# A change to a kernel

A Trainium2 kernel in raw Bass. Each change is traced through the code before it is run; then its result is given, and at the end why.

## The inputs

The reference program's inputs, by name, type and shape:

~~~text
L0_attn_x: float32 [1, 4096, 256]
L0_attn_ln_w: float32 [256]
L0_attn_ln_b: float32 [256]
L0_attn_W_in: float32 [256, 768]
L0_attn_conv_w: float32 [384, 3]
L0_attn_A: float32 [16, 16]
L0_attn_Bm: float32 [16, 384]
L0_attn_Cm: float32 [384, 16]
L0_attn_W_out: float32 [384, 256]
L0_ffn_sim_matrix: float32 [256, 16]
L0_ffn_gates: float32 [16]
L0_ffn_q_proj: float32 [16, 256, 128]
L0_ffn_k_proj: float32 [16, 256, 128]
L0_ffn_v_proj: float32 [16, 256, 128]
L0_ffn_o_proj: float32 [16, 128, 256]
L0_c: float32 [1, 256]
L0_wmod: float32 [256, 1536]
~~~

## The kernel

This version passes the check below. Parts that the changes do not touch are left out, as marked.

~~~python
from contextlib import ExitStack
import concourse.bass as bass
from concourse import mybir
F32 = mybir.dt.float32
F32R = mybir.dt.float32r
ALU = mybir.AluOpType
ACT = mybir.ActivationFunctionType
AX_X = mybir.AxisListType.X
def adaln_block_kernel(nc, x, ln_w, ln_b, w_in, conv_w, a_mat, a_mat_t, bm_t, cm_t, w_out,
                       sim, gates, q_proj, k_proj, v_proj, o_proj, cond, wmod, out):
    P = 128
    N, C = x.shape
    KC = C // P
    INNER = w_in.shape[1] // 2
    FI = INNER // P
    S = a_mat.shape[0]
    TAPS = conv_w.shape[1]
    E, _, H = q_proj.shape
    BT = 512
    TT = BT // P
    NB = N // BT
# ... lines 22 to 27 left out
    GT = BT * S // P
    SCAN = BT.bit_length() - 1
# ... lines 30 to 37 left out
    def upto(i, p, per, k=0):
        return i * (2 * per) + (p * per + k)
    def wait(eng, sem, value):
        if not isinstance(value, int) or value > 0:
            eng.wait_ge(sem, value)
    class Link:
        def __init__(self, eng, sem, per):
            self.eng, self.sem, self.per, self.n, self.base = eng, sem, per, 0, 0
        def block(self, i, p):
            assert self.n in (0, self.per), (self.sem, self.n)
            self.n, self.base = 0, upto(i, p, self.per)
        def done(self, ins):
            ins.then_inc(self.sem, 1)
            self.n += 1
        def wait(self):
            self.eng.wait_ge(self.sem, self.base + self.n)
# ... lines 54 to 64 left out
    with ExitStack() as whole:
# ... lines 66 to 69 left out
        def sem(name):
            return whole.enter_context(nc.semaphore(name))
# ... lines 72 to 75 left out
        modv = sb("modv", [P, 6, C])
# ... lines 77 to 79 left out
        ps = whole.enter_context(nc.psum_tensor("ps", [P, 8, 512], F32))
        memory = sb("memory", [P, 11 * C * TT + 768])
# ... lines 82 to 99 left out
        xt = carve([TT, C])
        hb = carve([TT, C])
        sg = carve([FI, BT])
        n2 = carve([TT, C], at=2 * X2_COLS)
        ht = carve([KC, BT], at=3 * X2_COLS)
        h2 = carve([TT, C])
        x2 = carve([TT, C])
        gy = carve([FI, BT])
        h2t = carve([KC, BT])
        wmod_at = taken[0]
        data = carve([FI, BT + TAPS - 1])
        cv = carve([FI, BT])
        wmod_ld = carve([KC, 6 * C], at=wmod_at)
# ... lines 113 to 116 left out
        powers_t = carve([2, P], at=6 * X2_COLS + FI * BT)
# ... lines 118 to 135 left out
        powers = sb("powers", [P, SCAN, pad + P])
# ... lines 137 to 144 left out
        wout = sb("wout", [P, FI, C])
# ... lines 146 to 151 left out
        cw = sb("cw", [P, FI, TAPS])
        bmt = sb("bmt", [P, FI, S])
        bst = sb("bst", [P, 3, TT, 6])
        mv = sb("mv", [P, 3, TT, 2])
        var_eps = sb("var_eps", [P, 3, TT])
        rs = sb("rs", [P, 3, TT])
# ... lines 158 to 160 left out
        carry = sb("carry", [P, 1])
# ... lines 162 to 188 left out
        pool_const = sem("pool_const")
        sig_ready = sem("sig_ready")
        win_hi_ready = sem("win_hi_ready")
# ... lines 192 to 197 stand in the diff
        parts_ready = sem("parts_ready")
        colnorm_mm = sem("colnorm_mm")
        col_ss = sem("col_ss")
# ... lines 201 to 204 left out
        mv_ready = sem("mv_ready")
# ... lines 206 to 208 left out
        ht_ready = sem("ht_ready")
        ht_lo_ready = sem("ht_lo_ready")
        proj_mm = sem("proj_mm")
        proj_evac = sem("proj_evac")
        conv_link = sem("conv_link")
# ... lines 214 to 216 left out
        u_ready = sem("u_ready")
        r_ready = sem("r_ready")
# ... lines 219 to 234 left out
        x2_ready = sem("x2_ready")
        h2_ready = sem("h2_ready")
        pool_b = sem("pool_b")
        mv2_ready = sem("mv2_ready")
        rs2_ready = sem("rs2_ready")
        sumsq_ready = sem("sumsq_ready")
        inv_norm_ready = sem("inv_norm_ready")
        h2_transposed = sem("h2_transposed")
# ... lines 243 to 260 left out
        max_red = sem("max_red")
        h_scaled = sem("h_scaled")
        win_free = sem("win_free")
# ... lines 264 to 278 stand in the diff
        def apart(eng):
            eng.sem_inc(carriers, 1)
        def pw_m(k, shift=0):
            return powers[:, k, pad - S * shift:pad - S * shift + P]
        with nc.Block() as block:
            @block.sync
            def _(sp):
                xv = tok_view(x)
                sp.dma_start(xt, xv[:, 0:TT, :]).then_inc(x_in, 16)
                cm_rows = [(cm_ld[n * S:(n + 1) * S, :], cm_t) for n in range(3)]
                params = [
# ... lines 290 to 295 left out
                    (sig_gates[:], gates.rearrange("(a e) -> a e", a=1).to_broadcast([P, E])),
                    (cw[:], conv_w.rearrange("(f p) j -> p f j", p=P)),
                    (bmt[:], bm_t.rearrange("(f p) s -> p f s", p=P)),
                    (wout[:], w_out.rearrange("(f p) n -> p f n", p=P)),
                ] + cm_rows
                assert len(params) == N_PARAMS
                for dst, src in params:
                    sp.dma_start(dst, src).then_inc(params_in, 16)
# ... lines 304 to 330 left out
                def x2_store(i, p):
                    sp.wait_ge(x2_ready, upto(i, p, 1, 1))
                    sp.dma_start(tok_view(x2_dram)[:, tiles(i, p, 0, TT), :], x2).then_inc(x2_out, 16)
                def x_load(i, p):
                    sp.wait_ge(r_ready, upto(i, p, 1, 0))
                    sp.dma_start(xt, xv[:, tiles(i, p, 0, TT), :]).then_inc(x_in, 16)
# ... lines 337 to 351 left out
                def slot(i, p, ahead):
                    if ahead >= 2:
                        x_load(i + 1, p)
                    if ahead >= 1:
                        states_round(*following(i, p))
                        x2_store(*following(i, p))
                    if ahead >= 2:
                        scan_load(i + 1, p)
                    if ahead == 0:
                        for g in range(NB):
                            if g == 0:
# ... lines 363 to 367 left out
                                sp.wait_ge(u_ready, NB)
# ... lines 369 to 384 left out
            def _(pool):
# ... lines 386 to 399 left out
                link_a, link_b = Link(pool, pool_a, POOL_A), Link(pool, pool_b, POOL_B)
                def inv_std(i, p, n):
                    pool.wait_ge(mv_ready, upto(i, p, 2, n + 1))
                    link_a.done(nc.gpsimd.tensor_tensor(var_eps[:, n], mv[:, n, :, 1], eps[:], ALU.add))
                    link_a.wait()
                    nc.gpsimd.tensor_tensor(rs[:, n], var_eps[:, n], minus_half[:], ALU.pow).then_inc(rs_ready, 1)
# ... lines 406 to 409 left out
                def low_hidden(i, p):
                    pool.wait_ge(ht_ready, upto(i, p, 1, 1))
                    nc.gpsimd.tensor_tensor(xt_lo[1 - p], ht, xt_hi[1 - p].bitcast(F32), ALU.subtract
                                            ).then_inc(ht_lo_ready, 1)
                def second_norm(i, p):
                    link_b.block(i, p)
                    pool.wait_ge(mv2_ready, upto(i, p, 1, 1))
                    link_b.done(nc.gpsimd.tensor_tensor(var_eps[:, 2], mv[:, 2, :, 1], eps[:], ALU.add))
                    link_b.wait()
                    nc.gpsimd.tensor_tensor(rs[:, 2], var_eps[:, 2], minus_half[:], ALU.pow).then_inc(rs2_ready, 1)
                def residual(i, p):
                    pool.wait_ge(n2_ready, upto(i, p, 1, 1))
                    ga = modv[:, 2:3, :].to_broadcast([P, TT, C])
                    nc.gpsimd.tensor_tensor(hb, hb, ga, ALU.mult).then_inc(h_scaled, 1)
                    wait(pool, x2_out, upto(i, p, 16, 0))
                    wait(pool, h2_ready, upto(i, p, 1, 0))
                    pool.wait_ge(h_scaled, upto(i, p, 1, 1))
                    nc.gpsimd.tensor_tensor(x2, xt, hb, ALU.add).then_inc(r_ready, 1)
                def conv_out(i, p):
                    pool.wait_ge(csig_ready, upto(i, p, 1, 1))
                    nc.gpsimd.tensor_tensor(sg, sg, cv, ALU.mult).then_inc(u_ready, 1)
                def row_norms(i, p):
                    pool.wait_ge(sumsq_ready, upto(i, p, 1, 1))
                    wait(pool, w_ready, upto(i, p, 1, 0))
                    apart(pool)
                    link_b.done(nc.gpsimd.tensor_scalar(sumsq[:], sumsq[:], 1e-24, None, ALU.max))
# ... lines 436 to 439 left out
                    nc.gpsimd.tensor_tensor(xt_lo[p], h2t, xt_hi[p].bitcast(F32), ALU.subtract
                                            ).then_inc(xlo_ready, 1)
                first_norms(0, 0)
                low_hidden(0, 0)
                pool.wait_ge(win_free, 1)
                residual(0, 0)
                conv_out(0, 0)
                def pieces(ahead, c, a):
                    if ahead >= 2:
                        first_norms(*a)
                    second_norm(*c)
                    if ahead >= 2:
                        low_hidden(*a)
                    row_norms(*c)
                    if ahead >= 2:
                        conv_out(*a)
                        residual(*a)
                pieces(2, (0, 0), (0, 1))
                def slot(i, p, ahead):
                    if ahead:
                        pieces(ahead, following(i, p), (i + 1, p))
                slots(pool, slot)
            @block.scalar
            def _(act):
# ... lines 464 to 466 left out
                nc.scalar.copy(win_hi, win).then_inc(win_hi_ready, 1)
                nc.scalar.copy(cm_parts[:], cm_ld).then_inc(cm_hi_ready, 1)
                act.wait_ge(pool_const, 1)
                nc.scalar.copy(ones_r[:], ones_f[0:1, :])
                def split_w(e0, e1):
                    for e in range(e0, e1):
                        act.wait_ge(w_in_sem[e % 2], 16 * 3 * (e // 2 + 1))
                        nc.scalar.copy(w_hi[:, :, e], wst[:, e % 2]).then_inc(w_hi_ready, 1)
                def hidden(i, p):
                    act.wait_ge(n2_transposed, upto(i, p, 1, 1))
                    wait(act, moe_mm, upto(i, p, STEPS, -2 * STEPS))
                    for k in range(KC):
                        nc.scalar.activation(ht[:, k], ps[:, X1 + k, :], ACT.Identity,
                                             bias=lnb[:, k:k + 1], scale=lnw[:, k:k + 1])
                        ins = nc.scalar.activation(xt_hi[1 - p][:, k], ps[:, X1 + k, :], ACT.Identity,
                                                   bias=lnb[:, k:k + 1], scale=lnw[:, k:k + 1])
# ... lines 483 to 488 stand in the diff
                            "p (f j) -> p f j", f=FI), 0.0)
                    else:
                        nc.scalar.copy(data[:, :, 0:TAPS - 1], data[:, :, BT:BT + TAPS - 1]).then_inc(halo_ready, 1)
                        act.wait_ge(halo_ready, upto(i, p, 1, 0))
                    for f in range(2 * FI):
# ... lines 494 to 500 stand in the diff
                            nc.scalar.activation(gy[:, f - FI], src, ACT.Sigmoid).then_inc(proj_evac, 1)
                def conv_sigmoid(i, p):
# ... lines 503 to 505 left out
                    nc.scalar.activation(sg, cv, ACT.Sigmoid).then_inc(csig_ready, 1)
                def bu_store(i, p):
                    act.wait_ge(bu_mm, upto(i, p, 1, 1))
                    wait(act, bu_out, upto(i, p, 16, 0))
                    nc.scalar.copy(bu[:], ps[0:S, X1, :]).then_inc(bu_ready, 1)
# ... lines 511 to 513 left out
                def row_squares(i, p):
                    act.wait_ge(h2_ready, upto(i, p, 1, 1))
                    wait(act, inv_norm_ready, upto(i, p, 1, 0))
                    wait(act, logits_mm, upto(i, p, 1, 0))
                    for t in range(TT):
                        ins = nc.scalar.activation(h2t[:, t // 2, (t % 2) * C:(t % 2 + 1) * C], h2[:, t], ACT.Square,
                                                   accum_out=sumsq[:, t:t + 1])
                    ins.then_inc(sumsq_ready, 1)
                def x_parts(i, p):
                    act.wait_ge(h2_transposed, upto(i, p, 1, 1))
                    act.wait_ge(sumsq_ready, upto(i, p, 1, 1))
                    src = ps[:, X1:X1 + 2, :]
                    nc.scalar.copy(h2t, src)
                    wait(act, moe_mm, upto(i, p, STEPS, -STEPS))
                    if not (isinstance(i, int) and 2 * i + p == NB - 1):
                        act.wait_ge(proj_mm, upto(i, p, 2 * FI, 4 * FI))
                    nc.scalar.copy(xt_hi[p], src).then_inc(h2t_ready, 1)
# ... lines 531 to 533 left out
                def evacuate(i, p, t):
                    act.wait_ge(qk_mm, upto(i, p, TT, t + 1))
                    wait(act, qk_out[t % 2], upto(i, p, 16 * TT // 2, 16 * (t // 2)))
                    nc.scalar.copy(qk_st[:, t % 2], ps[:, QK_BANK, 0:2 * P].rearrange("p (a n) -> p a n", a=2)
# ... lines 538 to 544 left out
                hidden(0, 0)
                project_out(0, 0, first=True)
                conv_sigmoid(0, 0)
# ... lines 548 to 559 stand in the diff
                        bu_store(*a)
                    exp(*c)
                    tile(2)
                    tile(3)
                pieces(2, (0, 0), (0, 1), lambda t: split_w(4 + 3 * t, 7 + 3 * t))
                def slot(i, p, ahead):
                    if ahead:
                        pieces(ahead, following(i, p), (i + 1, p), lambda t: evacuate(i, p, t))
                    else:
                        act.wait_ge(q_in, 16)
                        act.wait_ge(moe_mm, (NB - 1) * STEPS)
                        nc.scalar.copy(q_hi[:, 0], q_st[:, 0]).then_inc(q_hi_ready, 1)
                        for t in range(TT):
                            for g in (2 * t, 2 * t + 1):
                                if g < NB - 1:
                                    act.wait_ge(kv_in[g], 32)
                                    nc.scalar.copy(k_hi[:, g * BT:(g + 1) * BT], k_t[:, g * BT:(g + 1) * BT]
# ... lines 577 to 583 left out
            def _(dve):
                pre = Link(dve, pre_dve, 0)
                dve.wait_ge(params_in, 16 * N_PARAMS)
                dve.wait_ge(sig_ready, 1)
                pre.done(nc.vector.tensor_tensor(c_sig[:], c_sig[:], c_col[:], ALU.mult))
                pre.wait()
                for k in range(KC):
                    ins = nc.vector.tensor_copy(c_bc[:, k, :], c_sig[:, k:k + 1].to_broadcast([P, P]))
                pre.done(ins)
                pre.done(nc.vector.tensor_tensor(sim_sq[:], simt, simt, ALU.mult))
                dve.wait_ge(a_in, 16 * 2 * NB)
                dve.wait_ge(pool_const, 2)
                for blk in (powers[:, 0, pad:], powers_t[:, 0]):
                    ins = nc.vector.tensor_tensor(blk, blk, ident[:], ALU.add)
# ... lines 598 to 600 left out
                nc.vector.tensor_copy(modv[:, 0], mod_ps[:, 0])
                nc.vector.tensor_scalar(modv[:, 1], mod_ps[:, 1], 1.0, None, ALU.add)
                nc.vector.tensor_copy(modv[:, 3], mod_ps[:, 3])
                nc.vector.tensor_scalar(modv[:, 4], mod_ps[:, 4], 1.0, None, ALU.add)
                for n, g in enumerate((2, 5)):
                    nc.vector.tensor_copy(modv[:, g], mod_ps[:, g])
                    ins = nc.vector.tensor_scalar(g_tmp[:, n], mod_ps[:, g], 0.0, 2.0, ALU.is_ge, ALU.mult)
                pre.done(ins)
                pre.wait()
                for n, g in enumerate((2, 5)):
                    nc.vector.scalar_tensor_tensor(out=modv[:, g], in0=modv[:, g], scalar=-1.0,
                                                   in1=modv[:, g], op0=ALU.mult, op1=ALU.max)
                    ins = nc.vector.tensor_scalar(g_tmp[:, n], g_tmp[:, n], -1.0, None, ALU.add)
                pre.done(ins)
                pre.wait()
                for n, g in enumerate((2, 5)):
                    ins = nc.vector.scalar_tensor_tensor(out=modv[:, g], in0=modv[:, g], scalar=0.25,
                                                         in1=g_tmp[:, n], op0=ALU.max, op1=ALU.mult)
# ... lines 619 to 622 left out
                nc.vector.tensor_tensor(win_lo, win, win_hi.bitcast(F32), ALU.subtract).then_inc(win_free, 1)
                dve.wait_ge(cm_hi_ready, 1)
                third = slice(2 * S, 3 * S)
                nc.vector.tensor_tensor(cm_parts[third, :], cm_ld[third, :], cm_parts[third, :].bitcast(F32),
# ... lines 627 to 633 stand in the diff
                        dve.wait_ge(w_hi_ready, e + 1)
                        tt(w_lo[:, :, e], wst[:, e % 2], w_hi[:, :, e].bitcast(F32), ALU.subtract
                           ).then_inc(w_lo_ready, 1)
                def stats(src, n, chain):
                    for t in range(TT):
                        ins = nc.vector.bn_stats(bst[:, n, t], src[:, t])
                    chain.done(ins)
                    chain.wait()
                    apart(dve)
                    for t in range(TT):
                        ins = nc.vector.bn_aggr(mv[:, n, t], bst[:, n, t])
                    return ins
                def normalize(dst, src, n):
# ... lines 647 to 654 stand in the diff
                        dve.wait_ge(x_in, upto(i, p, 16, 16))
# ... lines 656 to 670 stand in the diff
                        wait(dve, bu_mm, upto(i, p, 1, 0))
                        dve.wait_ge(rs_ready, upto(i, p, 2, 2))
                        normalize(n2, hb, 1).then_inc(n2_ready, 1)
                def conv_piece(j, i, p):
# ... lines 675 to 691 stand in the diff
                def carry_in(i, p):
                    dve.wait_ge(scan_in, upto(i, p, 16, 16))
                    dve.wait_ge(carry_mm, upto(i, p, 1, 0))
                    tt(scan_s[0][0:S, 0:1], scan_s[0][0:S, 0:1], ps[0:S, X0, P:P + 1], ALU.add
                       ).then_inc(carry_added, 1)
                def scan_step(k, i, p):
                    if k == 0 and isinstance(i, int) and i == 0 and p == 0:
                        dve.wait_ge(scan_in, 16)
                    dve.wait_ge(scan_mm, upto(i, p, SCAN, k + 1))
                    tt(scan_s[(k + 1) % 2][:], scan_s[k % 2][:], ps[:, X0, (k % 2) * GT:(k % 2 + 1) * GT], ALU.add
                       ).then_inc(scan_add, 1)
                def state_parts(i, p):
                    dve.wait_ge(scan_add, upto(i, p, SCAN, SCAN))
                    wait(dve, st_out, upto(i, p, 32, 0))
                    nc.vector.tensor_copy(s_parts[:, 0], scan_s[SCAN % 2][:]).then_inc(s_hi_ready, 1)
                    dve.wait_ge(s_hi_ready, upto(i, p, 1, 1))
                    tt(s_parts[:, 1], scan_s[SCAN % 2][:], s_parts[:, 0].bitcast(F32), ALU.subtract
                       ).then_inc(s_parts_ready, 1)
                def gate_times_y(i, p):
                    dve.wait_ge(y_mm, upto(i, p, 1, 1))
                    dve.wait_ge(proj_evac, upto(i, p, 2 * FI, 2 * FI))
                    tt(gy, gy, ps[:, X0:X0 + FI, :], ALU.mult).then_inc(gy_ready, 1)
                def op(ins):
                    more.done(ins)
                out_ps = ps[:, X0:X0 + 2, :].rearrange("p b (t c) -> p (b t) c", c=C)
                def x2_piece(n, i, p):
# ... lines 718 to 750 stand in the diff
                    link = more
                    if n == 0:
                        dve.wait_ge(logits_mm, upto(i, p, 1, 1))
                        dve.wait_ge(inv_norm_ready, upto(i, p, 1, 1))
                        op(tt(lg[:], ps[:, X0, 0:TT * E].rearrange("p (t e) -> p t e", e=E),
                              wide(inv_norm[:].rearrange("p (t a) -> p t a", a=1)), ALU.mult))
                        link.wait()
                        op(tt(lg[:], lg[:], wide(sig_gates[:].rearrange("p (a e) -> p a e", a=1)), ALU.subtract))
                    elif n == 1:
                        link.wait()
                        ts(gated[:], lg[:], 0.0, None, ALU.max)
                        ts(hard[:], lg[:], 0.0, None, ALU.is_gt)
                        op(tr(top[:], lg[:], AX_X, ALU.max))
                        link.wait()
                        op(tr(g_max[:], gated[:], AX_X, ALU.max))
                    elif n == 2:
                        link.wait()
                        tt(shifted[:], gated[:], wide(g_max[:]), ALU.subtract).then_inc(shifted_ready, 1)
                        ts(inactive[:], g_max[:], 0.0, None, ALU.is_le)
                        op(tt(pick[:], lg[:], wide(top[:]), ALU.is_equal))
                        link.wait()
                        op(tt(pick[:], pick[:], rank[:], ALU.mult))
                    elif n == 3:
                        link.wait()
                        op(tr(top[:], pick[:], AX_X, ALU.max))
                        link.wait()
                        op(tt(first_hot[:], rank[:], wide(top[:]), ALU.is_equal))
                    elif n == 4:
                        link.wait()
                        op(nc.vector.scalar_tensor_tensor(out=lg_rest[:], in0=first_hot[:], scalar=-1e30,
                                                          in1=lg[:], op0=ALU.mult, op1=ALU.add))
                        link.wait()
                        op(tr(top[:], lg_rest[:], AX_X, ALU.max))
                    elif n == 5:
                        link.wait()
                        op(tt(pick[:], lg_rest[:], wide(top[:]), ALU.is_equal))
                        link.wait()
                        op(tt(pick[:], pick[:], rank[:], ALU.mult))
                    elif n == 6:
                        link.wait()
                        op(tr(top[:], pick[:], AX_X, ALU.max))
                        link.wait()
                        op(tt(pick[:], rank[:], wide(top[:]), ALU.is_equal))
                    elif n == 7:
                        link.wait()
                        op(tt(pick[:], pick[:], first_hot[:], ALU.add))
                        link.wait()
                        op(tt(pick[:], pick[:], wide(inactive[:]), ALU.mult))
                        link.wait()
                        op(tt(pick[:], pick[:], hard[:], ALU.add))
                    elif n == 8:
                        dve.wait_ge(exp_ready, upto(i, p, 1, 1))
                        link.wait()
                        op(tt(pick[:], pick[:], shifted[:], ALU.mult))
                        link.wait()
                        op(tr(w_sum[:], pick[:], AX_X, ALU.add))
                    elif n == 9:
                        link.wait()
                        op(nc.vector.reciprocal(w_sum[:], w_sum[:]))
                        link.wait()
                        op(tt(w_cur[:, p], pick[:], wide(w_sum[:]), ALU.mult))
# ... lines 812 to 818 stand in the diff
                    elif kind == "conv" and ahead >= 2:
                        conv_piece(n, *a)
                    elif kind == "carry":
                        carry_in(*c)
                    elif kind == "gate":
                        gate_times_y(*c)
                    elif kind == "x2":
                        x2_piece(n, *c)
                    elif kind == "route":
                        route_piece(n, *c)
                def max_piece(n):
# ... lines 830 to 837 stand in the diff
                ins.then_inc(sn_ready, 1)
                for k in range(1, SCAN):
                    dve.wait_ge(pow_mm, k)
# ... lines 841 to 847 stand in the diff
                norm_piece(1, 0, 1)
# ... lines 849 to 865 stand in the diff
                split_w(10, E)
                def slot(i, p, ahead):
                    c, a = following(i, p), (i + 1, p)
                    dve.wait_ge(w_ready, upto(i, p, 1, 1))
                    for s in range(STEPS):
                        t, e = divmod(s, E)
                        dve.wait_ge(moe_mm, upto(i, p, STEPS, s + 1))
                        src, w, dst = ps[:, s % MOE_BANKS, 0:H3], w_cur[:, p, t, e:e + 1], acc[:, t % 2]
                        if e == 0:
                            wait(dve, qk_mm, upto(i, p, TT, t - 1))
                            wait(dve, v_out[t % 2], upto(i, p, 16 * TT // 2, 16 * (t // 2)))
                            ts(dst, src, w, None, ALU.mult).then_inc(moe_acc, 1)
                        else:
                            dve.wait_ge(moe_acc, upto(i, p, STEPS, s))
                            nc.vector.scalar_tensor_tensor(out=dst, in0=src, scalar=w, in1=dst,
                                                           op0=ALU.mult, op1=ALU.add).then_inc(moe_acc, 1)
                        if ahead:
# ... lines 883 to 892 stand in the diff
                            max_piece((s - MAX_FROM) // 2)
                slots(dve, slot)
            @block.tensor
            def _(pe):
# ... lines 897 to 904 left out
                    ins = nc.tensor.matmul(ps[:, QK_BANK, 0:E], ones_f[:], sim_sq[:, k, :],
                                           start=(k == 0), stop=(k == KC - 1))
# ... lines 907 to 913 stand in the diff
                                                      n2[:, t, k * P:(k + 1) * P], ident[:])
                    ins.then_inc(n2_transposed, 1)
# ... lines 916 to 921 stand in the diff
                        for n, (a, b) in enumerate(((win_hi, xt_hi), (win_hi, xt_lo), (win_lo, xt_hi))):
                            ins = nc.tensor.matmul(ps[:, X0 + (f + 2) % 3, :], a[:, k, cols], b[1 - p][:, k, :],
                                                   start=(k == 0 and n == 0), stop=(k == KC - 1 and n == 2))
                    ins.then_inc(proj_mm, 1)
                def input_term(i, p):
                    pe.wait_ge(u_ready, upto(i, p, 1, 1))
                    pe.wait_ge(proj_evac, upto(i, p, 2 * FI, 2 * FI))
                    wait(pe, h2t_ready, upto(i, p, 1, 0))
                    for f in range(FI):
                        ins = nc.tensor.matmul(ps[0:S, X1, :], bmt[:, f, :], sg[:, f, :],
                                               start=(f == 0), stop=(f == FI - 1))
                    ins.then_inc(bu_mm, 1)
                def carry_piece(i, p):
                    pe.wait_ge(w_ready, upto(i, p, 1, 0))
                    pe.wait_ge(s_parts_ready, upto(i, p, 1, 0))
                    nc.tensor.matmul(ps[0:S, X0, P:P + 1], powers[:, 0, pad + P - S:pad + P],
                                     scan_s[SCAN % 2][:, GT - 1:GT], start=True, stop=True).then_inc(carry_mm, 1)
                def scan_piece(k, i, p, first=False):
                    d = 1 << k
                    if k:
                        pe.wait_ge(scan_add, upto(i, p, SCAN, k))
                    elif first:
                        pe.wait_ge(scan_in, 16)
                    else:
                        pe.wait_ge(carry_added, upto(i, p, 1, 0))
                    src, dst = scan_s[k % 2], ps[:, X0, (k % 2) * GT:(k % 2 + 1) * GT]
                    if d < GT:
                        nc.tensor.matmul(dst[:, d:GT], pw_m(k), src[:, 0:GT - d], start=True, stop=True)
                        ins = nc.tensor.matmul(dst[:, 0:d], pw_m(k, 1), src[:, GT - d:GT], start=True, stop=True)
# ... lines 951 to 959 stand in the diff
                    ins.then_inc(y_mm, 1)
                def out_piece(i, p):
                    pe.wait_ge(gy_ready, upto(i, p, 1, 1))
                    for t in range(TT):
                        dst = ps[:, X0 + t // 2, (t % 2) * C:(t % 2 + 1) * C]
                        for f in range(FI):
                            ins = nc.tensor.matmul(dst, gy[:, f, t * P:(t + 1) * P], wout[:, f, :],
                                                   start=(f == 0), stop=(f == FI - 1))
                    ins.then_inc(out_mm, 1)
                def h2_transposes(i, p):
                    pe.wait_ge(h2_ready, upto(i, p, 1, 1))
                    if not (isinstance(i, int) and 2 * i + p == NB - 1):
                        pe.wait_ge(proj_evac, upto(i, p, 2 * FI, 4 * FI))
                    for k in range(KC):
                        for t in range(TT):
                            ins = nc.tensor.transpose(ps[:, X1 + k, t * P:(t + 1) * P],
                                                      h2[:, t, k * P:(k + 1) * P], ident[:])
                    ins.then_inc(h2_transposed, 1)
# ... lines 978 to 999 left out
                n2_transposes(0, 0)
                pe.wait_ge(win_free, 1)
                for f in range(2 * FI):
                    project(f, 0, 0)
                pe.wait_ge(col_ss, 1)
                for k in range(1, SCAN):
# ... lines 1006 to 1009 left out
                input_term(0, 0)
                pe.wait_ge(pow_ready, SCAN)
# ... lines 1012 to 1021 stand in the diff
                pe.wait_ge(sn_ready, 1)
                logits_piece(0, 0)
                input_term(0, 1)
                pe.wait_ge(w_lo_ready, E)
                def slot(i, p, ahead):
                    c, a = following(i, p), (i + 1, p)
                    pe.wait_ge(xlo_ready, upto(i, p, 1, 1))
                    for s in range(STEPS):
# ... lines 1030 to 1036 left out
                                    w_part[:, k, e].rearrange("p t h -> p (t h)"),
                                    start=(k == 0 and n == 0), stop=(k == KC - 1 and n == 2))
                        ins.then_inc(moe_mm, 1)
# ... lines 1040 to 1051 stand in the diff
                                h2_transposes(*c)
                            if s == PE_LOGITS:
                                logits_piece(*c)
                        if ahead >= 2:
                            if s == PE_TRANSPOSE_N2:
                                n2_transposes(*a)
                            if PE_PROJECT <= s < PE_PROJECT + 2 * FI:
                                project(s - PE_PROJECT, *a)
                            if s == PE_BU:
                                input_term(*a)
                        if not ahead and s >= MAX_FROM and (s - MAX_FROM) % 2 == 0 and (s - MAX_FROM) // 2 < MAX_EARLY:
# ... lines 1063 to 1071 left out
        o_hi = sb("o_hi", [P, E, C], F32R)
        o_lo = sb("o_lo", [P, E, C], F32R)
        o_stage = k_t.rearrange("p (e c) -> p e c", e=E)
        PB = 3
# ... lines 1076 to 1084 left out
        y = carve([2, C], at=2 * N + 4 * BT)
        yo = carve([2, C], at=2 * N + 4 * BT + 2 * C)
        x2b = sb("x2b", [P, TT, C])
# ... lines 1088 to 1114 left out
        S_BANK, MAX_BANK, O_BANK, Y_BANK, NEG_BANK = 0, 2, 3, 5, 7
# ... lines 1116 to 1131 left out
        with nc.Block() as block:
# ... lines 1133 to 1151 left out
            def _(pool):
                def finish_tile(i, p, t):
                    pool.wait_ge(y_acc, upto(i, p, TT * E, (t + 1) * E))
                    wait(pool, out_done[t % 2], upto(i, p, 16 * TT // 2, 16 * (t // 2)))
                    nc.gpsimd.tensor_tensor(yo[:, t % 2], y[:, t % 2], modv[:, 5], ALU.mult).then_inc(yo_scaled, 1)
# ... lines 1157 to 1159 left out
                    nc.gpsimd.tensor_tensor(yo[:, t % 2], yo[:, t % 2], x2b[:, t], ALU.add).then_inc(yo_ready, 1)
                def body(i, p, first, last):
# ... lines 1162 to 1180 left out
            def _(act):
# ... lines 1182 to 1184 left out
                def split_q(i, p):
                    act.wait_ge(q_in, upto(i, p, 16, 16))
                    nc.scalar.copy(q_hi[:, p], q_st[:, p]).then_inc(q_hi_ready, 1)
                def split_v(g):
                    act.wait_ge(kv_in[g], 32)
                    nc.scalar.copy(v_hi[:, g * TT:(g + 1) * TT], v_all[:, g * TT:(g + 1) * TT]).then_inc(v_hi_ready, 1)
                def max_row(i, p):
                    act.wait_ge(neg_mm, upto(i, p, 1, 1))
                    nc.scalar.copy(neg_row[:, p], ps[0:1, NEG_BANK, :]).then_inc(neg_row_ready, 1)
                def start():
                    last_keys = slice(N - BT, N)
                    act.wait_ge(kv_in[NB - 1], 32)
                    nc.scalar.copy(k_hi[:, last_keys], k_t[:, last_keys]).then_inc(k_hi_ready, 1)
# ... lines 1198 to 1201 left out
                def body(i, p, first, last):
                    more = not last and not (isinstance(i, int) and i == NB // 2 - 1)
                    for j in range(NT):
# ... lines 1205 to 1210 left out
                        if first and O_FROM <= j < O_FROM + E // 2:
                            pair = slice(2 * (j - O_FROM), 2 * (j - O_FROM) + 2)
                            nc.scalar.copy(o_hi[:, pair], o_stage[:, pair]).then_inc(o_hi_ready, 1)
# ... lines 1214 to 1226 left out
                    nc.scalar.copy(ot_hi[:, p], ps[:, O_BANK + p, :]).then_inc(ot_hi_ready, 1)
# ... lines 1228 to 1231 left out
            def _(dve):
# ... lines 1233 to 1270 left out
                def low_part(i, p, j):
                    dve.wait_ge(p_hi_ready, upto(i, p, NT, j + 1))
                    wait(dve, pv_mm, upto(i, p, NT, j - PB + 1))
                    nc.vector.tensor_tensor(p_lo[:, j % PB], pf[:, j % PB], p_hi[:, j % PB].bitcast(F32),
                                            ALU.subtract).then_inc(p_lo_ready, 1)
                def accumulate(i, p, j):
                    t, pair = divmod(j, PAIRS)
                    dve.wait_ge(o_mm, upto(i, p, NT, j + 1))
                    for n in range(2):
                        e = 2 * pair + n
                        src, w = ps[:, Y_BANK + j % 2, n * C:(n + 1) * C], w_out_s[:, p, t, e:e + 1]
                        if e == 0:
                            wait(dve, yo_ready, upto(i, p, TT, t - 1))
                            nc.vector.tensor_scalar(y[:, t % 2], src, w, None, ALU.mult).then_inc(y_acc, 1)
                        else:
                            dve.wait_ge(y_acc, upto(i, p, TT * E, t * E + e))
                            nc.vector.scalar_tensor_tensor(out=y[:, t % 2], in0=src, scalar=w, in1=y[:, t % 2],
                                                           op0=ALU.mult, op1=ALU.add).then_inc(y_acc, 1)
                def body(i, p, first, last):
# ... lines 1290 to 1305 left out
                    nc.vector.tensor_tensor(w_out_s[:, p], w_all[:, tiles(i, p, 0, TT), :],
                                            inv_sum[:].to_broadcast([P, TT, E]), ALU.mult).then_inc(w_out_ready, 1)
                    dve.wait_ge(ot_hi_ready, upto(i, p, 1, 1))
                    nc.vector.tensor_tensor(ot_lo[:, p], ps[:, O_BANK + p, :], ot_hi[:, p].bitcast(F32),
                                            ALU.subtract).then_inc(ot_lo_ready, 1)
# ... lines 1311 to 1318 left out
            def _(pe):
# ... lines 1320 to 1333 left out
                def scores(i, p, j):
# ... lines 1335 to 1338 left out
                    keys, dst = slice(j * P, (j + 1) * P), ps[:, S_BANK + j % 2, :]
# ... lines 1340 to 1342 left out
                    nc.tensor.matmul(dst, ones_r[:], neg_row[:, p], start=False, stop=True).then_inc(s_mm, 1)
                def values(i, p, j):
# ... lines 1345 to 1347 left out
                    dst, buf = ps[:, O_BANK + p, :], j % PB
                    nc.tensor.matmul(dst, v_hi[:, j], p_hi[:, buf], start=(j == 0), stop=False)
                    nc.tensor.matmul(dst, v_lo[:, j], p_hi[:, buf], start=False, stop=False)
                    nc.tensor.matmul(dst, v_hi[:, j], p_lo[:, buf], start=False, stop=(j == NT - 1)).then_inc(pv_mm, 1)
                def project(i, p, j):
# ... lines 1353 to 1357 left out
                    rows, dst = slice(t * P, (t + 1) * P), ps[:, Y_BANK + j % 2, :]
# ... lines 1359 to 1421 left out
~~~

## The check

Each version is built for the chip and then run in the instruction-level simulator with its race detector on. The run must end, and the outputs must be finite and agree with the reference within bounds. A version can fail by a data race, a semaphore race, a deadlock, NaN or inf, wrong values, a read of memory that it has not written, or a refusal by the build. The simulator fills memory that was never written with NaN and refuses most reads of bytes that still belong to an earlier tile. The race detector takes semaphore waits and drains, with what follows from them, as order. Queue order serves between TensorE's matmuls and transposes, except in the row-tile case below; on another engine it does not order a compute instruction's write after an earlier compute instruction's read, whatever the distance. It also counts as data races, when nothing orders them, two engines on one PSUM bank and 32-partition quadrant, reads included; two matmuls from different row tiles of one tiling mode into one bank and quadrant; and two Pool instructions in which different Q7 cores both read or both write the same 16 partitions, the cores being counted from each operand's start partition. A wait on an engine's compute instruction covers its earlier compute instructions. Most reads of SBUF or PSUM bytes last written under another tensor's name are refused, padding included.

## Change 1, to the kernel above

~~~diff
--- before.py
+++ after.py
@@ -192,6 +192,7 @@
         cm_hi_ready = sem("cm_hi_ready")
         pre_dve = sem("pre_dve")
         sn_ready = sem("sn_ready")
+        wout_ready = sem("wout_ready")
         col_inv_ready = sem("col_inv_ready")
         mod_mm = sem("mod_mm")
         mod_ready = sem("mod_ready")
@@ -264,15 +265,16 @@
         STEPS = TT * E
         MOE_BANKS, QK_BANK = 4, 7
         X0, X1, X2 = 4, 5, 6
-        DVE_A, DVE_B, POOL_A, POOL_B = 5, 25, 2, 2
+        DVE_A, DVE_B, POOL_A, POOL_B = 4, 23, 2, 2
+        DVE_ROUTE = 45
         N_PARAMS = 13
         MAX_FROM, MAX_EARLY = 6, TT * (KG - 1)
-        PE_SCAN, PE_Y, PE_OUT, PE_TRANSPOSE_N2, PE_PROJECT = 1, 16, 19, 22, 27
-        PE_TRANSPOSE_H2, PE_LOGITS, PE_BU, DVE_ROUTE = 35, 40, 45, 42
+        SCAN_AT = {1 + 2 * k: k for k in range(SCAN)}
+        PE_TRANSPOSE_N2, PE_Y, PE_OUT, PE_PROJECT, PE_TRANSPOSE_H2, PE_LOGITS, PE_BU = 19, 22, 26, 30, 39, 43, 48
         DVE_PIECES = {
-            0: ("carry", 0), 11: ("norm", 0), 13: ("norm", 1), 14: ("norm", 2), 15: ("norm", 3), 16: ("norm", 4),
-            17: ("gate", 0), 18: ("norm", 5), 20: ("x2", 0), 21: ("x2", 1), 22: ("x2", 2), 23: ("x2", 3),
-            26: ("x2", 4), 27: ("x2", 5), 29: ("x2", 6), 31: ("conv", 0), 33: ("conv", 1), 35: ("conv", 2),
+            0: ("carry", 0), 2: ("norm", 0), 6: ("norm", 1), 9: ("norm", 2), 12: ("norm", 3), 15: ("norm", 4),
+            23: ("gate", 0), 28: ("x2", 0), 30: ("x2", 1), 32: ("x2", 2), 33: ("x2", 3), 36: ("x2", 4),
+            34: ("conv", 0), 38: ("conv", 1),
         }
         def tiles(i, p, t=0, n=1):
             return bass.ds(i * (2 * TT) + p * TT + t, n)
@@ -483,6 +485,7 @@
                     ins.then_inc(ht_ready, 1)
                 def project_out(i, p, first=False):
                     wait(act, conv_ready, upto(i, p, 1, 0))
+                    wait(act, u_ready, upto(i, p, 1, 0))
                     if first:
                         act.wait_ge(mod_mm, 1)
                         nc.scalar.mul(data[:, :, 0:TAPS - 1], ident[:, 0:FI * (TAPS - 1)].rearrange(
@@ -494,7 +497,8 @@
                         act.wait_ge(proj_mm, upto(i, p, 2 * FI, f + 1))
                         src = ps[:, X0 + (f + 2) % 3, :]
                         if f < FI:
-                            nc.scalar.copy(data[:, f, TAPS - 1:], src).then_inc(proj_evac, 1)
+                            nc.scalar.copy(data[:, f, TAPS - 1:], src)
+                            nc.scalar.mul(cv[:, f], src, cw[:, f, TAPS - 1:TAPS]).then_inc(proj_evac, 1)
                         else:
                             if f == FI:
                                 wait(act, out_mm, upto(i, p, 1, 0))
@@ -548,12 +552,13 @@
                 split_w(1, 4)
                 bu_store(0, 0)
                 def pieces(ahead, c, a, tile):
+                    if ahead >= 2:
+                        hidden(*a)
                     tile(0)
                     if ahead >= 2:
-                        hidden(*a)
                         project_out(*a)
+                    tile(1)
                     row_squares(*c)
-                    tile(1)
                     x_parts(*c)
                     if ahead >= 2:
                         conv_sigmoid(*a)
@@ -627,7 +632,7 @@
                                         ALU.subtract).then_inc(parts_ready, 1)
                 dve.wait_ge(mod_ready, 1)
                 link, more = Link(dve, dve_a, DVE_A), Link(dve, dve_b, DVE_B)
-                taps = Link(dve, conv_link, 2)
+                taps = Link(dve, conv_link, TAPS - 2)
                 tt, tr, ts = nc.vector.tensor_tensor, nc.vector.tensor_reduce, nc.vector.tensor_scalar
                 def split_w(e0, e1):
                     for e in range(e0, e1):
@@ -647,8 +652,16 @@
                     for t in range(TT):
                         ins = ts(dst[:, t], src[:, t], mv[:, n, t, 0:1], rs[:, n, t:t + 1], ALU.subtract, ALU.mult)
                     return ins
-                def wide_c(n):
-                    return modv[:, n:n + 1, :].to_broadcast([P, TT, C])
+                def modulate(dst, src, n, first):
+                    for t in range(TT):
+                        ins = nc.vector.scalar_tensor_tensor(out=dst[:, t], in0=src[:, t], scalar=mv[:, n, t, 0:1],
+                                                             in1=modv[:, first], op0=ALU.subtract, op1=ALU.mult)
+                    return ins
+                def shift(dst, n, second):
+                    for t in range(TT):
+                        ins = nc.vector.scalar_tensor_tensor(out=dst[:, t], in0=dst[:, t], scalar=rs[:, n, t:t + 1],
+                                                             in1=modv[:, second], op0=ALU.mult, op1=ALU.add)
+                    return ins
                 def norm_piece(n, i, p):
                     if n == 0:
                         link.block(i, p)
@@ -656,15 +669,13 @@
                         stats(xt, 0, link).then_inc(mv_ready, 1)
                     elif n == 1:
                         wait(dve, r_ready, upto(i, p, 1, 0))
+                        dve.wait_ge(mv_ready, upto(i, p, 2, 1))
+                        link.done(modulate(hb, xt, 0, 1))
+                    elif n == 2:
+                        link.wait()
                         dve.wait_ge(rs_ready, upto(i, p, 2, 1))
-                        link.done(normalize(hb, xt, 0))
-                    elif n == 2:
-                        link.wait()
-                        link.done(tt(hb, hb, wide_c(1), ALU.mult))
+                        link.done(shift(hb, 0, 0))
                     elif n == 3:
-                        link.wait()
-                        link.done(tt(hb, hb, wide_c(0), ALU.add))
-                    elif n == 4:
                         link.wait()
                         stats(hb, 1, link).then_inc(mv_ready, 1)
                     else:
@@ -675,17 +686,13 @@
                     if j == 0:
                         taps.block(i, p)
                         dve.wait_ge(proj_evac, upto(i, p, 2 * FI, FI))
-                        wait(dve, u_ready, upto(i, p, 1, 0))
                     else:
                         taps.wait()
                     for f in range(FI):
-                        src, w = data[:, f, j:j + BT], cw[:, f, j:j + 1]
-                        if j == 0:
-                            ins = ts(cv[:, f], src, w, None, ALU.mult)
-                        else:
-                            ins = nc.vector.scalar_tensor_tensor(out=cv[:, f], in0=src, scalar=w, in1=cv[:, f],
-                                                                 op0=ALU.mult, op1=ALU.add)
-                    if j < TAPS - 1:
+                        ins = nc.vector.scalar_tensor_tensor(out=cv[:, f], in0=data[:, f, j:j + BT],
+                                                             scalar=cw[:, f, j:j + 1], in1=cv[:, f],
+                                                             op0=ALU.mult, op1=ALU.add)
+                    if j < TAPS - 2:
                         taps.done(ins)
                     else:
                         ins.then_inc(conv_ready, 1)
@@ -718,33 +725,28 @@
                     if n == 0:
                         more.block(i, p)
                         dve.wait_ge(out_mm, upto(i, p, 1, 1))
-                        wait(dve, h2_transposed, upto(i, p, 1, 0))
-                        wait(dve, sumsq_ready, upto(i, p, 1, 0))
-                        op(tt(h2, out_ps, wide_c(2), ALU.mult))
+                        dve.wait_ge(r_ready, upto(i, p, 1, 1))
+                        tt(x2, x2, out_ps, ALU.add).then_inc(x2_ready, 1)
                     elif n == 1:
-                        dve.wait_ge(r_ready, upto(i, p, 1, 1))
-                        more.wait()
-                        tt(x2, x2, h2, ALU.add).then_inc(x2_ready, 1)
-                    elif n == 2:
                         dve.wait_ge(x2_ready, upto(i, p, 1, 1))
                         for t in range(TT):
                             ins = nc.vector.bn_stats(bst[:, 2, t], x2[:, t])
                         op(ins)
-                    elif n == 3:
+                    elif n == 2:
                         more.wait()
                         apart(dve)
                         for t in range(TT):
                             ins = nc.vector.bn_aggr(mv[:, 2, t], bst[:, 2, t])
                         ins.then_inc(mv2_ready, 1)
-                    elif n == 4:
-                        dve.wait_ge(rs2_ready, upto(i, p, 1, 1))
-                        op(normalize(h2, x2, 2))
-                    elif n == 5:
-                        more.wait()
-                        op(tt(h2, h2, wide_c(4), ALU.mult))
+                    elif n == 3:
+                        wait(dve, h2_transposed, upto(i, p, 1, 0))
+                        wait(dve, sumsq_ready, upto(i, p, 1, 0))
+                        dve.wait_ge(mv2_ready, upto(i, p, 1, 1))
+                        op(modulate(h2, x2, 2, 4))
                     else:
                         more.wait()
-                        tt(h2, h2, wide_c(3), ALU.add).then_inc(h2_ready, 1)
+                        dve.wait_ge(rs2_ready, upto(i, p, 1, 1))
+                        shift(h2, 2, 3).then_inc(h2_ready, 1)
                 def wide(a):
                     return a.to_broadcast([P, TT, E])
                 def route_piece(n, i, p):
@@ -812,7 +814,7 @@
                     else:
                         link.wait()
                         nc.vector.tensor_copy(w_all[:, tiles(i, p, 0, TT), :], w_cur[:, p]).then_inc(w_ready, 1)
-                X2_PIECES, ROUTE_PIECES = 7, 11
+                NORM_PIECES, X2_PIECES, ROUTE_PIECES = 5, 5, 11
                 def piece(n, kind, c, a, ahead):
                     if kind == "norm" and ahead >= 2:
                         norm_piece(n, *a)
@@ -830,8 +832,9 @@
                     g, t = divmod(n, TT)
                     dve.wait_ge(max_mm, n + 1)
                     tr(mx[:, t, g:g + 1], ps[:, X0 + n % 2, :], AX_X, ALU.max).then_inc(max_red, 1)
-                for n in range(6):
+                for n in range(NORM_PIECES):
                     norm_piece(n, 0, 0)
+                tt(wout[:], wout[:], modv[:, 2:3, :].to_broadcast([P, FI, C]), ALU.mult).then_inc(wout_ready, 1)
                 dve.wait_ge(col_inv_ready, 1)
                 for k in range(KC):
                     ins = tt(sn[:, k], simt[:, k], col_inv[:], ALU.mult)
@@ -841,7 +844,7 @@
                     nc.vector.tensor_copy(powers[:, k, pad:], ps[:, QK_BANK, 0:P])
                     nc.vector.tensor_copy(powers_t[:, k % 2], ps[:, QK_BANK, P:2 * P]).then_inc(pow_ready, 1)
                 split_w(0, 1)
-                for n in range(TAPS):
+                for n in range(TAPS - 1):
                     conv_piece(n, 0, 0)
                 split_w(1, 4)
                 norm_piece(0, 0, 1)
@@ -849,17 +852,14 @@
                 for k in range(SCAN):
                     scan_step(k, 0, 0)
                 state_parts(0, 0)
-                for n in range(2, 6):
+                for n in range(2, NORM_PIECES):
                     norm_piece(n, 0, 1)
                 gate_times_y(0, 0)
                 split_w(4, 7)
-                for n in range(4):
+                for n in range(X2_PIECES):
                     x2_piece(n, 0, 0)
-                conv_piece(0, 0, 1)
-                for n in range(4, X2_PIECES):
-                    x2_piece(n, 0, 0)
-                conv_piece(1, 0, 1)
-                conv_piece(2, 0, 1)
+                for n in range(TAPS - 1):
+                    conv_piece(n, 0, 1)
                 split_w(7, 10)
                 for n in range(ROUTE_PIECES):
                     route_piece(n, 0, 0)
@@ -883,10 +883,10 @@
                             if s in DVE_PIECES:
                                 kind, n = DVE_PIECES[s]
                                 piece(n, kind, c, a, ahead)
-                            if PE_SCAN <= s < PE_SCAN + SCAN:
-                                scan_step(s - PE_SCAN, *c)
-                            if s == PE_SCAN + SCAN - 1:
-                                state_parts(*c)
+                            if s in SCAN_AT:
+                                scan_step(SCAN_AT[s], *c)
+                                if SCAN_AT[s] == SCAN - 1:
+                                    state_parts(*c)
                             if s >= DVE_ROUTE and s - DVE_ROUTE < ROUTE_PIECES:
                                 route_piece(s - DVE_ROUTE, *c)
                         elif s >= MAX_FROM and (s - MAX_FROM) % 2 == 1 and (s - MAX_FROM) // 2 < MAX_EARLY:
@@ -907,7 +907,6 @@
                 ins.then_inc(colnorm_mm, 1)
                 def n2_transposes(i, p):
                     pe.wait_ge(n2_ready, upto(i, p, 1, 1))
-                    wait(pe, x2_ready, upto(i, p, 1, 0))
                     for k in range(KC):
                         for t in range(TT):
                             ins = nc.tensor.transpose(ps[:, X1 + k, t * P:(t + 1) * P],
@@ -916,6 +915,7 @@
                 def project(f, i, p):
                     if f == 0:
                         pe.wait_ge(ht_lo_ready, upto(i, p, 1, 1))
+                        wait(pe, x2_ready, upto(i, p, 1, 0))
                     wait(pe, proj_evac, upto(i, p, 2 * FI, f - 2))
                     cols = slice(f * P, (f + 1) * P)
                     for k in range(KC):
@@ -951,9 +951,11 @@
                     else:
                         ins = nc.tensor.matmul(dst, pw_m(k, d // GT), src[:], start=True, stop=True)
                     ins.then_inc(scan_mm, 1)
-                def y_piece(i, p):
+                def y_piece(i, p, ahead):
                     pe.wait_ge(st_in, upto(i, p, 48, 48))
                     pe.wait_ge(bu_ready, upto(i, p, 1, 1))
+                    if ahead >= 2:
+                        pe.wait_ge(ht_ready, upto(i, p, 1, 2))
                     for f in range(FI):
                         ins = nc.tensor.matmul(ps[:, X0 + f, :], cm_parts[:, f * P:(f + 1) * P], st_parts[:],
                                                start=True, stop=True)
@@ -1012,10 +1014,11 @@
                 for k in range(SCAN):
                     scan_piece(k, 0, 0, first=True)
                 pe.wait_ge(bu_ready, 1)
+                n2_transposes(0, 1)
                 pe.wait_ge(parts_ready, 1)
-                y_piece(0, 0)
+                pe.wait_ge(wout_ready, 1)
+                y_piece(0, 0, 2)
                 out_piece(0, 0)
-                n2_transposes(0, 1)
                 for f in range(2 * FI):
                     project(f, 0, 1)
                 h2_transposes(0, 0)
@@ -1040,12 +1043,12 @@
                         if e == 2 and t:
                             qk_transposes(i, p, t - 1)
                         if ahead:
-                            if s == PE_SCAN - 1:
+                            if s == 0:
                                 carry_piece(*c)
-                            if PE_SCAN <= s < PE_SCAN + SCAN:
-                                scan_piece(s - PE_SCAN, *c)
+                            if s in SCAN_AT:
+                                scan_piece(SCAN_AT[s], *c)
                             if s == PE_Y:
-                                y_piece(*c)
+                                y_piece(*c, ahead)
                             if s == PE_OUT:
                                 out_piece(*c)
                             if s == PE_TRANSPOSE_H2:
~~~

### Trace

1. Hunks, in order.
 - New semaphore `wout_ready`.
 - `DVE_A` 5→4, `DVE_B` 25→23, `DVE_ROUTE` 45, and new step tables. Scan steps go to s=1,3,…,17 and `PE_TRANSPOSE_N2`=19 now precedes `PE_Y`=22.
 - ACT `project_out` waits on `u_ready` and writes both `data` and `cv`.
 - ACT `pieces` puts `hidden` first and `tile(1)` before `row_squares`.
 - `taps` gets per = TAPS-2.
 - `modulate`/`shift` replace normalize and two wide operations on `hb` and `h2`.
 - The convolution drops its multiply piece.
 - `x2_piece` has 5 pieces, without the gate multiply.
 - `wout` is scaled in place by `modv[:,2]`.
 - Startup loops are reordered.
 - The `x2_ready` wait moves from `n2_transposes` to `project`.
 - `y_piece` waits on `ht_ready` and the PE startup order changes.

2. Link counts. The norm chain makes stats 1, modulate 1, shift 1, stats 1 = 4 = `DVE_A`. x2 makes one in piece 1 and one in piece 3, so 2. Route pieces 0 to 9 make 2,2,2,2,2,2,2,3,2,2 = 21, giving 23 = `DVE_B`. The old `taps` per 2 with `j < TAPS - 1` gives TAPS=3. The new per is 1, with one `done` at j=0. All `block` asserts hold.

3. Arithmetic. `modulate` then `shift` gives (x-mean)·modv[first]·rs+modv[second]. The indices are (1,0) for `hb` and (4,3) for `h2`, the old scale and shift pairs. `wout` columns are output channels, so scaling them by `modv[:,2]` equals `out_ps` times the gate. The last tap reads `data[:, f, TAPS-1:]`, which is exactly `src`, with weight `cw[:, f, TAPS-1:TAPS]`. The values agree.

4. Is `cv` safe on ACT? Its old readers are `conv_piece` on DVE, `conv_sigmoid` on ACT and `conv_out` on Pool. `wait(act, u_ready, upto(i,p,1,0))` for block n wants n, which is `conv_out` of n-1. That waited on `csig_ready`, which waited on `conv_ready`. DVE then waits `proj_evac` FI before reading `cv` and `data`. The copy has no increment, but the mul after it does, and a wait on an engine's compute instruction covers its earlier compute instructions. `cw` arrives through `params_in`, which DVE awaited before the norms that lead to `proj_mm`.

5. `wmod_ld` starts where `data` starts. Does `cv` overwrite it too early? The first call has `act.wait_ge(mod_mm, 1)` ahead of both writes, and `wmod_ld` spans 6·KC·C columns. With C=256 and FI=3 (384 over 128), that is 3072 against 1542+1536, so `cv` ends six columns past `wmod_ld`. No other printed carve reaches those six columns, so the overlap likely adds no tenant but `wmod_ld`.

6. Is `wout` read before scaling? `wout_ready` follows the DVE tensor operation, which comes after `params_in` and `mod_ready`. PE has `pe.wait_ge(wout_ready, 1)` before `y_piece(0,0,2)` and `out_piece`. No other printed reader exists.

7. Banks for `n2_transposes`, now at s=19, are 5 and 6. Bank 5 held `bu(c)`, read by ACT. The old order had `y_piece` wait on `bu_ready` first; that wait now comes at s=22. Is ACT's read unordered? At s=1 `scan_piece(0)` waits `carry_added`. `carry_in(c)` waits `scan_in` at `upto(i,p,16,16)`, 32 for (0,1), the load of c's own scan input. That data is made from `bu` after `bu_store`. The SP lines of `scan_load` are left out, but its input must already follow `bu_ready`. At startup `pe.wait_ge(bu_ready, 1)` stands directly before `n2_transposes(0, 1)`.

8. The other tenants of banks 5 and 6. Bank 6 held projection f=3, covered by `input_term`'s `proj_evac` wait. The h2 transposes of the previous block are covered by its `h2t_ready` wait at count n. `out_piece` output in bank 5 is from n-2, already awaited by `project` of n-1. No collision remains.

9. `y_piece(c)` writes banks 4, 5 and 6 after the n2 transposes. `ht_ready` at `upto(i,p,1,2)` for c=m is m+2, the count once `hidden` of m+1 ends. Startup wants 2, which is `hidden(0,1)`. `project` f=0 writes 6, f=1 writes 4, f=2 writes 5. Its `x2_ready` wait at n covers `x2_piece(0)` of c reading banks 4 and 5, and `ht_lo_ready` covers `hidden` reading bank 6.

10. Same-engine DVE hazards. Modulate reads `mv[:,0]` after a `mv_ready` wait; shift follows `link.wait()`. Next-block stats on `mv[:,0]` follow `x_in`, whose load waited `r_ready`, which waited `n2_ready`. `hb` is rewritten after `r_ready`. `x2_piece(0)` waits `r_ready`. Residual rewrites `x2` only after the previous `h2_ready`. `h2` is rewritten after `h2_transposed` and `sumsq_ready`. `rs[:,2]` is consumed before later `more` waits that cover the shift. These close.

11. Startup deadlock? PE waits for n2 of (0,1). DVE does norm 0 and 1, nine scan steps already issued by PE, then norm 2 to 4, needing Pool `first_norms(0,1)`, next in Pool's queue. ACT reaches `hidden(0,1)` after `bu_store(0,0)`, then y can run. ACT `split_w(4,7)` pairs with DVE's after the gate; `project_out(0,1)` follows x2 on DVE. ACT `split_w(7,10)` needs DVE's, which comes after two conv pieces fed by `proj_evac`. `row_squares` then feeds Pool and routing. It runs.

12. n2 is ready at DVE s=15, transposes at 19, hidden, y at 22, gate at 23, out at 26, x2 at 28, project at 30 to 33 and on to 35, conv at 34 and 38, h2 at 36, h2 transposes at 39, logits at 43, route at 45, u and bu at 48, exp before route piece 8 at s=53. `tile(0)` wants `qk_mm` from s=18 and `tile(1)` from s=34, after `project_out`; the next transpose of bank 7 is at s=50. PE runs at most four MoE banks ahead, and no needed producer stands behind its consumer. With ahead=1 the `ht_ready` wait is dropped along with the n2 transposes.

13. Operand legality. `scalar_tensor_tensor` takes `[P,1]` pointer scalars and at most one PSUM tensor appears (`out_ps`). `nc.scalar.mul` with a `[P,1]` factor is new. The Trainium skill's page "ScalarE: Activation LUTs" says scale may be a per-partition pointer operand, so the engine allows it.

14. Weighing. No fault was met. The riskiest access is the earlier write of bank 5 by `n2_transposes`, closed by the `carry_added` wait in `scan_piece`; the next is `cv` on ACT, closed by the new `u_ready` wait. The residual risk lies in left-out lines of SP and of the ACT and memory set-up. The forecast is a pass.

Verdict before the run: it passes the check (chance of passing: 85 in 100).

### Result

The version deadlocked.

~~~text
DeadlockException: Deadlock detected!
simulate(): machine quiescent with 14 timeline(s) still parked — deadlock:
  Core 0: PE waits for PL, PL waits for DVE, DVE waits for PE.
  The program has branches, so an instruction said to be still to come may never run.
  Core 0: PE is stuck at I-6337 (EventSemaphore, just before kernel.py:923): ht_lo_ready (Sem131) is 2 and must be >= 3. PL I-593 (TensorTensor, kernel.py:414) would add 1, but comes 2 instructions after I-589, where PL is stuck; 3 more instructions would add to it.
  Core 0: PL 
~~~

## Trying a fix

PE is stuck in `project` at f=0: `ht_lo_ready` is 2 and must be 3. The add is `low_hidden` on Pool (PL), which `pieces` puts behind `second_norm(*c)`. The message is cut before PL's own wait is named; the likely one is `mv2_ready`, since PL waits for DVE. That increment is `x2_piece(2)`, which the new `DVE_PIECES` runs at s=32, after `moe_mm` has gained 33 in the slot. PE stops at s=30 (`PE_PROJECT`) with 31, so DVE cannot start s=31. Before the change the piece with `mv2_ready` ran at s=23, ahead of `PE_PROJECT` 27. A repair can free `low_hidden(*a)` from `second_norm(*c)`. It needs only `ht_ready`, fed by the transposes at s=19. Swapping the two on Pool keeps the new step tables. No other printed place has this inversion.

~~~diff
--- before.py
+++ after.py
@@ -450,7 +450,6 @@
                     if ahead >= 2:
                         first_norms(*a)
+                        low_hidden(*a)
                     second_norm(*c)
-                    if ahead >= 2:
-                        low_hidden(*a)
                     row_norms(*c)
                     if ahead >= 2:
~~~

`project` at s=30 now depends on Pool work that ends with `ht_ready`, so DVE reaches s=32 and `second_norm` supplies `rs2_ready` before `x2_piece(4)` at s=36. At startup `y_piece` already needs `hidden(0, 1)`, so the swap adds no cycle there. Link counts and space are unchanged, and `hidden`'s `moe_mm` wait still guards `xt_lo`. The new risk is a race elsewhere in change 1 that the deadlock hid, perhaps in aliased memory whose layout is left out. Chance of passing: 82 in 100.

The patched version passed the check.

The run confirms that the swap on Pool removes the cycle, with no data race or semaphore race behind it; the patched version was not run on a chip. The message is cut before it names Pool's wait, but `second_norm` has only one wait on DVE, the one on `mv2_ready`, and moving `low_hidden` ahead of it ended the deadlock. The patch cures the fault. It adds no wait and keeps all of change 1. What it gives up is little: `second_norm(*c)` now queues behind `low_hidden(*a)`, but its `mv2_ready` already came after `ht_ready` of the block ahead, since `y_piece` waits for that before the output of c is made. No other place needs mending.

## Why change 1 failed

The rule comes from the code: each engine issues its stream in order, and a wait blocks what follows, even work that does not need it. The old kernel had the same Pool order and was protected by its table, which placed the `mv2_ready` piece ahead of `PE_PROJECT`. A chip would hang too: the Trainium skill's page "Debugging Trainium Hangs" names an unsatisfiable set of semaphore waits as a cause.

The trace in hindsight. Step 12 went wrong in the second half of this sentence: "PE runs at most four MoE banks ahead, and no needed producer stands behind its consumer." It listed x2 "at 28" as one event and project "at 30 to 33", and gave only the last x2 piece a step of its own ("h2 at 36"), without placing the middle pieces at 30, 32 and 33. It also never walked Pool's order in a slot. The bound on how far PE may lead says nothing here, since DVE at step s waits for PE's matmul of that same step.

The printed `pieces` on Pool and the two tables were enough: comparing 32, the new step of `mv2_ready`, with `PE_PROJECT`=30 shows the cycle before any run.

Step 11 tested startup only, where it does run: DVE issues all x2 pieces of (0, 0) before any conv piece of (0, 1), with no MoE step between them. Step 14's "No fault was met" rests on step 12, and its residual doubt was put on left-out lines although the deciding ones are printed. The patched version changes only printed Pool lines.

To carry over. When a step table of a software pipeline is moved on two engines, list for each wait the step of its producer, and include a third engine whose unchanged queue order puts one block's work behind another's. Here, with that queue order, the `mv2_ready` step could be no later than the step that needs `ht_lo_ready`; the same step would do, since PE issues the MoE matmuls of a step before its `project`.
